# A change to a kernel

A Trainium2 kernel in raw Bass. Each change is traced through the code before it is run; then its result is given, and at the end why.

## The inputs

The reference program's inputs, by name, type and shape:

~~~text
x: float32 [2, 64, 256]
ctx_1024: float32 [2, 1024, 256]
mask_BxS2_bf1: bool [2, 1024]
L0_xattn_ln_x_g: float32 [256]
L0_xattn_ln_x_b: float32 [256]
L0_xattn_ln_l_g: float32 [256]
L0_xattn_ln_l_b: float32 [256]
L0_xattn_qn_g: float32 [64]
L0_xattn_kn_g: float32 [64]
L0_xattn_Wq: float32 [256, 1024]
L0_xattn_Wkv: float32 [256, 2048]
L0_xattn_Wout: float32 [1024, 256]
L0_xattn_bout: float32 [256]
L0_attn_ln_scale: float32 [256]
L0_attn_ln_bias: float32 [256]
L0_attn_qkv_kernel: float32 [256, 3, 1024]
L0_attn_out_kernel: float32 [1024, 256]
L0_ffn_proj: float32 [256, 16]
L0_ffn_C1: float32 [16, 128]
L0_ffn_Win1: float32 [257, 128]
L0_ffn_Wout1: float32 [1024, 128]
L0_ffn_C2: float32 [16, 128]
L0_ffn_Win2: float32 [1025, 128]
L0_ffn_Wout2: float32 [256, 128]
~~~

## The kernel

This version passes the check below. Parts that the changes do not touch are left out, as marked.

~~~python
from contextlib import ExitStack
import concourse.bass as bass
from concourse import mybir
F32 = mybir.dt.float32
F32R = mybir.dt.float32r
BF16 = mybir.dt.bfloat16
ACT = mybir.ActivationFunctionType
ALU = mybir.AluOpType
AX = mybir.AxisListType
P = 128
BIG = 3.0e38
def perceiver_layer(nc, x, ctx, mask, ln_x_g, ln_x_b, ln_l_g, ln_l_b, qn_g, kn_g, Wq, Wkv, Wout, bout,
                    ln_scale, ln_bias, qkv_kernel, out_kernel, proj, C1, Win1, Wout1, C2, Win2, Wout2, out):
    B, M, D = x.shape
    J = ctx.shape[1]
    INNER = Wq.shape[1]
    DH = qn_g.shape[0]
    H = INNER // DH
    DC = D // P
    G = H // 2
    NT = J // P
    KW = J + M
    NB = NT + 1
# ... lines 24 to 29 stand in the diff
    OC = O // P
    assert B * M == P and 2 * DH == P and R == P and D == 2 * P and KW == 1088 and B == 2
    x_rows = x.rearrange("b m d -> (b m) d")
    out_rows = out.rearrange("b m d -> (b m) d")
    ctx_tiles = ctx.rearrange("b (t p) d -> (b t) p d", p=P)
    wq_v = Wq.rearrange("(c p) n -> p c n", p=P)
# ... lines 36 to 39 left out
    with ExitStack() as stack:
        def sb(name, shape, dt=F32):
            return stack.enter_context(nc.sbuf_tensor(name, shape, dt))
        def sem(name):
            return stack.enter_context(nc.semaphore(name))
# ... lines 45 to 49 left out
        wkh = sb("wkh", [P, DC, INNER], F32R)
        wkl = sb("wkl", [P, DC, INNER], F32R)
        wvh = sb("wvh", [P, DC, INNER], F32R)
        wvl = sb("wvl", [P, DC, INNER], F32R)
        wraw = sb("wraw", [P, DC, INNER])
# ... lines 55 to 60 left out
        xth = sb("xth", [P, 2, DC, P], F32R)
        xtl = sb("xtl", [P, 2, DC, P], F32R)
        sk = sb("sk", [P, 2, INNER])
        qbd = sb("qbd", [P, UNITS, P])
        mbias = sb("mbias", [P, B, KW], BF16)
        rows = sb("rows", [P, 3, D])
        oT = sb("oT", [P, G, P])
        xb = sb("xb", [P, D])
# ... lines 69 to 72 left out
        small = sb("small", [P, 262])
        tsm = sb("tsm", [P, 192])
        warm = sb("warm", [P, 2])
# ... lines 76 to 83 stand in the diff
        gl = early(4, 0, D)
        bl = early(4, D, D)
# ... lines 86 to 91 stand in the diff
        rstd = small[:, 24:28]
        n2 = small[:, 28:60].rearrange("p (s n) -> p s n", s=2)
        sd = small[:, 60:92].rearrange("p (s n) -> p s n", s=2)
        rn = small[:, 92:124].rearrange("p (s n) -> p s n", s=2)
        nmax = small[:, 124:124 + UNITS]
        rsum = small[:, 140:140 + UNITS]
# ... lines 98 to 110 stand in the diff
        outk_sb = b0keys[:, DC * 3 * INNER:DC * 3 * INNER + G * D].rearrange("p (g n) -> p g n", g=G)
        wout_sb = wraw[:, :, :].rearrange("p c n -> p (c n)").rearrange("p (g n) -> p g n", g=G)
        wout1_sb = sk[:, 0, :].rearrange("p (c r) -> p c r", c=OC)
# ... lines 114 to 120 left out
        tail = {}
# ... lines 122 to 130 left out
        banks = stack.enter_context(nc.psum_tensor("banks", [P, 8, 512], F32))
        w_x = sem("w_x")
        w_k = [sem("w_k0"), sem("w_k1")]
        w_v = sem("w_v")
        w_q = sem("w_q")
        w_rows = sem("w_rows")
        w_gain = sem("w_gain")
        w_mask = sem("w_mask")
        ones_ready = sem("ones_ready")
        w_lrows = sem("w_lrows")
        z1_ready = sem("z1_ready")
# ... lines 142 to 144 left out
        zeroed = sem("zeroed")
        lat_mv = sem("lat_mv")
        lat_rs = sem("lat_rs")
        lat_hat = sem("lat_hat")
        ln_ready = sem("ln_ready")
# ... lines 150 to 153 left out
        wk_hi = sem("wk_hi")
        wk_lo = sem("wk_lo")
        wv_hi = sem("wv_hi")
        wv_lo = sem("wv_lo")
        mask_ready = sem("mask_ready")
# ... lines 159 to 164 left out
        xth_ready = sem("xth_ready")
        xtl_ready = sem("xtl_ready")
        lnT_ready = sem("lnT_ready")
        k_ps = sem("k_ps")
        sq_ready = sem("sq_ready")
        n2_ready = sem("n2_ready")
        sd_ready = sem("sd_ready")
        rnp_ready = sem("rnp_ready")
# ... lines 173 to 186 stand in the diff
        rinv_ready = sem("rinv_ready")
        pt_ps = sem("pt_ps")
# ... lines 189 to 199 left out
        t_mv = sem("t_mv")
        t_rs = sem("t_rs")
# ... lines 202 to 221 left out
        f_ready = sem("f_ready")
# ... lines 223 to 244 left out
        t_st = tsm[:, 0:6]
        t_mvv = tsm[:, 6:8]
        t_ve = tsm[:, 8:9]
        t_rstd = tsm[:, 9:10]
# ... lines 249 to 251 left out
        zraw = tsm[:, 58:74]
# ... lines 253 to 257 left out
        kk = tsm[:, 154:170]
        supp = tsm[:, 170:171]
# ... lines 260 to 271 stand in the diff
            return v.rearrange("(a d) -> a d", a=1).to_broadcast([P, D])
        def block_of(u, j):
            return sp2[:, u % 2, j * P:j * P + (P if j < NT else M)], (P if j < NT else M)
        T3 = [(0, 4), (4, 8), (8, NB)]
# ... lines 276 to 292 stand in the diff
            sp.dma_start(outk_sb, outk_v).then_inc(w_tail["outk"], 16)
# ... lines 294 to 300 stand in the diff
            sp.wait_ge(xnl_ready, B * NT)
            sp.dma_start(win1_sb, Win1[0:D, :].rearrange("(c p) r -> p c r", p=P)).then_inc(w_tail["ffn_b"], 16)
            sp.dma_start(wout2_sb, Wout2.rearrange("(c p) r -> p c r", p=P)).then_inc(w_tail["ffn_a"], 16)
            with nc.allow_non_contiguous_dma(reason="two bias columns"):
                sp.dma_start(bcols[:, 0:1], Win1[D:D + 1, :].rearrange("a r -> r a")).then_inc(w_tail["bias"], 16)
                sp.dma_start(bcols[:, 1:2], Win2[O:O + 1, :].rearrange("a r -> r a")).then_inc(w_tail["bias"], 16)
            sp.dma_start(rows[:, 0, :], row(ln_scale)).then_inc(w_tail["rows2"], 16)
            sp.dma_start(rows[:, 1, :], row(ln_bias)).then_inc(w_tail["rows2"], 16)
            sp.wait_ge(out_ready, 1)
            sp.dma_start(out_rows, tail["fo"]).then_inc(stored, 16)
            sp.wait_ge(stored, 16)
        @block.gpsimd
        def _(pool):
            own = [0]
            def link(ins):
# ... lines 316 to 323 stand in the diff
                rsqrt_var(mv[:, k % 4, :], ve[:, k % 4:k % 4 + 1], rstd[:, k % 4:k % 4 + 1], 1e-5).then_inc(rstd_ready, 1)
# ... lines 325 to 331 stand in the diff
                nc.gpsimd.tensor_tensor(xn[:, k % 2, :], xg[:, :], rows[:, 1, :], ALU.add).then_inc(xn_ready, 1)
                link(nc.gpsimd.tensor_tensor(xnh[:, k, :], xg[:, :], rows[:, 1, :], ALU.add))
                pool.wait_ge(xn_ready, k + 1)
                nc.gpsimd.tensor_tensor(xnl[:, k, :], xn[:, k % 2, :], xnh[:, k, :].bitcast(F32),
                                        ALU.subtract).then_inc(xnl_ready, 1)
            link(nc.gpsimd.memset(mhalf, -0.5))
# ... lines 338 to 369 stand in the diff
            nc.gpsimd.tensor_tensor(tail["dm"][:, M:P], ident[:, M:P], ident[:, 0:M], ALU.subtract)
# ... lines 371 to 379 stand in the diff
            def link(ins):
                own[0] += 1
                ins.then_inc(achain, 1)
# ... lines 383 to 416 stand in the diff
                    b, t = divmod(n - 1, NT)
                    if n == FA + 1 and h == 0:
                        act.wait_ge(lns_ready, 1)
                        act.wait_ge(mask_ready, 1)
                    ins = nc.scalar.activation(knT[:, b, 4 * h:4 * h + 4, t * P:(t + 1) * P],
                                               bank.rearrange("p (g j) -> p g j", g=4), ACT.Copy)
                ins.then_inc(kt_ready, 1)
# ... lines 424 to 444 left out
            def heads_out(u):
                b, g = divmod(u, G)
                act.wait_ge(o_ps, u + 1)
                for h in range(2):
                    last = nc.scalar.activation(oT[h * DH:(h + 1) * DH, g, b * M:(b + 1) * M],
                                                banks[h * DH:(h + 1) * DH, 7, h * M:(h + 1) * M], ACT.Copy)
                last.then_inc(o_ready, 1)
            def wk_high(h):
                act.wait_ge(w_k[h], 16)
                cols = slice(h * 512, (h + 1) * 512)
                nc.scalar.activation(wkh[:, :, cols], wraw[:, :, cols], ACT.Copy).then_inc(wk_hi, 1)
            act.wait_ge(ones_ready, 1)
# ... lines 457 to 513 stand in the diff
                probs_high(u, 2)
                if u + 1 < UNITS and u != G - 1:
                    exponentials(u + 1)
# ... lines 517 to 524 stand in the diff
                    act.wait_ge(w1T_ps, 1)
                    nc.scalar.activation(wout1T, banks[:, 0:2, :].rearrange("p a n -> p (a n)"), ACT.Copy)
                    nc.scalar.activation(wout2T, banks[:, 2, 0:D], ACT.Copy).then_inc(w1T_ready, 1)
# ... lines 528 to 534 left out
            for e in range(2):
                last = nc.scalar.activation(hq[:, :, e * M:(e + 1) * M], hps[:, :, M:P], ACT.Copy)
# ... lines 537 to 561 left out
        def _(dve):
            own = [0]
            def link(ins):
                own[0] += 1
                ins.then_inc(dchain, 1)
                dve.wait_ge(dchain, own[0])
            def stats(src, dst, tmp6):
                link(nc.vector.bn_stats(tmp6, src))
                return nc.vector.bn_aggr(dst, tmp6)
            def center(dst, src, mean, rs):
                return nc.vector.tensor_scalar(dst, src, mean, rs, ALU.subtract, ALU.mult)
            def tile_stats(k):
                dve.wait_ge(w_ctx[k % 4], 16 * (k // 4 + 1))
                if k >= 4:
                    dve.wait_ge(xhat_ready, k - 3)
                stats(raw[:, k % 4, :], mv[:, k % 4, :], st[:, k % 2, :]).then_inc(mv_ready, 1)
            def tile_center(k):
                dve.wait_ge(rstd_ready, k + 1)
                center(raw[:, k % 4, :], raw[:, k % 4, :], mv[:, k % 4, 0:1], rstd[:, k % 4:k % 4 + 1]).then_inc(xhat_ready, 1)
            def xt_low(n):
                dve.wait_ge(xth_ready, n + 1)
                if n == 0:
# ... lines 584 to 603 stand in the diff
                    dve.wait_ge(mask_ready, 1)
                if u >= 2:
# ... lines 606 to 612 left out
            def probs_low(u, c):
# ... lines 614 to 616 left out
                nc.vector.tensor_tensor(ptl[0:rows_, j0:j1, :], banks[0:rows_, 6, 0:(j1 - j0) * P].rearrange(
                    "p (j r) -> p j r", j=j1 - j0), pth[0:rows_, j0:j1, :].bitcast(F32), ALU.subtract).then_inc(ptl_ready, 1)
            def mixT_low(u):
                dve.wait_ge(uth_ready, u + 1)
                nc.vector.tensor_tensor(utl[:, :, :], banks[:, 7, D:2 * D].rearrange("p (c r) -> p c r", c=DC),
# ... lines 622 to 697 stand in the diff
                if u + 1 < UNITS and u != G - 1 and not keys:
                    logits_max(u + 1)
                probs_low(u, 2)
                if u + 1 < UNITS and u != G - 1 and keys:
                    logits_max(u + 1)
# ... lines 703 to 710 stand in the diff
                    logits_max(u + 1)
                if u + 1 < UNITS:
                    inverse_sum(u + 1)
            mixT_low(UNITS - 1)
            def norm(s, src, dst):
                stats(src, t_mvv, t_st).then_inc(t_mv, 1)
                dve.wait_ge(t_rs, s + 1)
                return center(dst, src, t_mvv[:, 0:1], t_rstd)
            dve.wait_ge(y_ps, 1)
# ... lines 720 to 730 stand in the diff
            link(nc.vector.tensor_tensor(tail["pr"], banks[:, 2:4, :].rearrange("p a n -> p (a n)"), tail["q2"], ALU.mult))
            nc.vector.tensor_reduce(logit, tail["pr"].rearrange("p (h d) -> p h d", d=DH), AX.X, ALU.add).then_inc(l_ready, 1)
            dve.wait_ge(dl_ps, 1)
            nc.vector.tensor_scalar(dmin, banks[:, 1, D:D + H], 0.0, None, ALU.min).then_inc(dl_ready, 1)
            nc.vector.tensor_scalar(dneg, banks[:, 1, D:D + H], -1.0, 0.0, ALU.mult, ALU.min).then_inc(dl_ready, 1)
# ... lines 736 to 740 left out
            nc.vector.tensor_tensor(tail["pr"].rearrange("p (h d) -> p h d", d=DH),
                                    banks[:, 6:8, :].rearrange("p a (h d) -> p (a h) d", d=DH),
                                    dmin.to_broadcast([P, H, DH]), ALU.mult).then_inc(w_ready, 1)
# ... lines 744 to 752 stand in the diff
            link(nc.vector.tensor_scalar(zz, zraw, zsort[:, 0:1], 0.5, ALU.subtract, ALU.mult))
            link(nc.vector.tensor_scalar(zrest, zsort, zsort[:, 0:1], 0.5, ALU.subtract, ALU.mult))
# ... lines 755 to 787 left out
        def _(pe):
            def transposes(dst, src, count, width=P, rows_=P):
                for i in range(count):
                    last = nc.tensor.transpose(dst[0:width, i * P:i * P + rows_], src(i), ident[0:rows_, 0:rows_])
                return last
            def norm_transposed(n):
                if n == 0:
                    pe.wait_ge(consts, 1)
                    pe.wait_ge(ln_ready, 1)
                    src = lnf
# ... lines 798 to 843 stand in the diff
                if part == 2:
                    ins.then_inc(s_ps, 1)
# ... lines 846 to 852 left out
            def mix(u):
# ... lines 854 to 858 left out
                for c, (j0, j1) in enumerate(T3):
                    pe.wait_ge(ptl_ready, 3 * u + c + 1)
                    for j in range(j0, j1):
# ... lines 862 to 864 left out
                        for i, (p_, x_) in enumerate(((pth, xh), (pth, xl), (ptl, xh))):
                            last = nc.tensor.matmul(banks[:, 7, 0:D], p_[0:r, j, :], x_, start=(j == 0 and i == 0),
                                                    stop=(j == NB - 1 and i == 2))
                last.then_inc(u_ps, 1)
            def mix_transposed(u):
                pe.wait_ge(un_ready, u + 1)
                transposes(banks[:, 7, D:2 * D], lambda c: un[:, c * P:(c + 1) * P], DC).then_inc(ut_ps, 1)
            def values(u):
# ... lines 873 to 924 stand in the diff
                if u > 0:
                    values(u - 1)
# ... lines 927 to 933 left out
                    logits(u + 1, 2)
                mix(u)
# ... lines 936 to 949 stand in the diff
            mix_transposed(UNITS - 1)
            values(UNITS - 1)
# ... lines 952 to 954 left out
            for g in range(G):
                last = nc.tensor.matmul(banks[:, 0, 0:D], oT[:, g, :], wout_sb[:, g, :], start=(g == 0), stop=(g == G - 1))
            last.then_inc(y_ps, 1)
# ... lines 958 to 1036 left out
~~~

## The check

Each version is built for the chip and then run in the instruction-level simulator with its race detector on. The run must end, and the outputs must be finite and agree with the reference within bounds. A version can fail by a data race, a semaphore race, a deadlock, NaN or inf, wrong values, a read of memory that it has not written, or a refusal by the build. The simulator fills memory that was never written with NaN and refuses most reads of bytes that still belong to an earlier tile.

## Change 1, to the kernel above

~~~diff
--- before.py
+++ after.py
@@ -24,6 +24,9 @@
     TILES = B * NT + 1
     UNITS = B * G
     FA = B * NT // 2
+    QI = 2
+    ITEMS_A = FA + 2
+    ITEMS = TILES + 1
     R = C1.shape[1]
     E = proj.shape[1]
     O = Wout1.shape[0]
@@ -76,8 +79,6 @@
         def early(g, at, width):
             return knT[:, 1, g, at:at + width]
         lat64 = early(0, 0, B * D)[0:M, :].rearrange("p (b d) -> p b d", b=B)
-        qsq = early(1, 0, INNER)
-        qn = early(2, 0, INNER)
         lnTf = early(3, 0, D).rearrange("p (c r) -> p c r", c=DC)
         lnf = early(3, D, D)
         lat = early(3, 2 * D, D)
@@ -86,6 +87,10 @@
         latg = early(4, 2 * D, D)
         wq_sb = knT[:, 1, 5:5 + DC, 0:INNER]
         mask8 = early(7, 0, B * J // 4).bitcast(mybir.dt.uint8).rearrange("p (b j) -> p b j", b=B)
+        def item(n):
+            return n if n < QI else n + 1
+        def tile(i):
+            return i if i < QI else i - 1
         st = small[:, 0:12].rearrange("p (s n) -> p s n", s=2)
         mv = small[:, 12:20].rearrange("p (s n) -> p s n", s=4)
         ve = small[:, 20:24]
@@ -98,13 +103,11 @@
         rinv = small[:, 156:156 + UNITS]
         mhalf = small[:, 172:188]
         qg = small[:, 188:192]
-        lst = small[:, 192:204].rearrange("p (s n) -> p s n", s=2)
-        lmv = small[:, 204:208].rearrange("p (s n) -> p s n", s=2)
-        lve = small[:, 208:210]
-        lrs = small[:, 210:212]
-        qn2 = small[:, 212:228]
-        qsd = small[:, 228:244]
-        qrn = small[:, 244:260]
+        lst = small[:, 192:198]
+        lmv = small[:, 198:200]
+        lve = small[:, 200:201]
+        lrs = small[:, 201:202]
+        mcol = small[:, 202:203]
         b0keys = knT[:, 0, :, :].rearrange("p g n -> p (g n)")
         b1keys = knT[:, 1, :, :].rearrange("p g n -> p (g n)")
         qkv_sb = b0keys[:, 0:DC * 3 * INNER].rearrange("p (c n) -> p c n", c=DC)
@@ -173,14 +176,7 @@
         kn_ready = sem("kn_ready")
         kt_ps = sem("kt_ps")
         kt_ready = sem("kt_ready")
-        q_ps = sem("q_ps")
-        qsq_ready = sem("qsq_ready")
-        qn2_ready = sem("qn2_ready")
-        qsd_ready = sem("qsd_ready")
-        qn_ready = sem("qn_ready")
-        qt_ps = sem("qt_ps")
         qg_ready = sem("qg_ready")
-        qbd_ready = sem("qbd_ready")
         s_ps = sem("s_ps")
         max_ready = sem("max_ready")
         exp_ready = sem("exp_ready")
@@ -260,12 +256,12 @@
         taus = tsm[:, 171:172]
         bcols = tsm[:, 172:174]
         tmp = tsm[:, 175:191]
-        def k_banks(n):
-            return 0 if n > FA or n % 2 == 0 else 3
+        def k_banks(i):
+            return 0 if i >= ITEMS_A or i % 2 == 0 else 3
         def t1_bank(n):
-            return 5 if n <= FA + 1 else 1
-        def t2_bank(n, h):
-            return 2 if h == 0 else (5 if n <= FA else 0)
+            return 1 if n > FA + 1 else (5 if n % 2 == 0 else 7)
+        def t2_bank(i, h):
+            return 2 if h == 0 else (6 if i < ITEMS_A else 0)
         block = stack.enter_context(nc.Block())
         logits_ps = banks[:, 3:6, :].rearrange("p a n -> p (a n)")[:, 0:KW]
         def row(v):
@@ -276,17 +272,33 @@
         @block.sync
         def _(sp):
             sp.dma_start(xb[:, :], x_rows).then_inc(w_x, 16)
+            sp.dma_start(gl, row(ln_l_g)).then_inc(w_lrows, 16)
+            sp.dma_start(bl, row(ln_l_b)).then_inc(w_lrows, 16)
             for k in range(B * NT):
                 if k >= 4:
                     sp.wait_ge(xn_ready, k - 3)
                 sp.dma_start(raw[:, k % 4, :], ctx_tiles[k]).then_inc(w_ctx[k % 4], 16)
+                if k == 0:
+                    sp.dma_start(rows[:, 0, :], row(ln_x_g)).then_inc(w_rows, 16)
+                    sp.dma_start(rows[:, 1, :], row(ln_x_b)).then_inc(w_rows, 16)
+                if k == 1:
+                    sp.dma_start(wq_sb, wq_v).then_inc(w_q, 16)
+                if k == 3:
+                    sp.dma_start(rows[:, 2, :], row(bout)).then_inc(w_rows, 16)
+                    for b in range(B):
+                        sp.dma_start(mask8[:, b, :], mask[b:b + 1, :].to_broadcast([P, J])).then_inc(w_mask, 16)
+                    with nc.allow_non_contiguous_dma(reason="four gain columns"):
+                        for i, g in enumerate((qn_g, kn_g)):
+                            for h in range(2):
+                                sp.dma_start(qg[h * DH:(h + 1) * DH, i:i + 1],
+                                             g.rearrange("(d a) -> d a", a=1)).then_inc(w_gain, 16)
                 if k == 4:
                     sp.wait_ge(ln_ready, 1)
                     for b in range(B):
                         sp.dma_start(lat64[:, b, :], lnf[b * M:(b + 1) * M, :]).then_inc(w_lat, 16)
                     sp.wait_ge(wk_lo, 2)
                     sp.dma_start(wraw[:, :, :], wkv_v[:, :, INNER:2 * INNER]).then_inc(w_v, 16)
-            sp.wait_ge(wv_lo, 1)
+            sp.wait_ge(wv_lo, 2)
             sp.dma_start(wout_sb, wout_v).then_inc(w_tail["wout"], 16)
             sp.wait_ge(s_ps, G)
             sp.dma_start(qkv_sb, qkv_v).then_inc(w_tail["qkv"], 16)
@@ -294,7 +306,7 @@
             sp.dma_start(cw[0:E, 0:R], C1).then_inc(w_tail["c"], 16)
             sp.dma_start(cw[0:E, R:2 * R], C2).then_inc(w_tail["c"], 16)
             sp.dma_start(proj_sb, proj.rearrange("(c p) e -> p c e", p=P)).then_inc(w_tail["c"], 16)
-            sp.wait_ge(kt_ps, 2 * TILES)
+            sp.wait_ge(kt_ps, 2 * ITEMS)
             sp.dma_start(wout1_sb, Wout1.rearrange("(c p) r -> p c r", p=P)).then_inc(w_tail["ffn_a"], 16)
             sp.dma_start(win2_sb, Win2[0:O, :].rearrange("(c p) r -> p c r", p=P)).then_inc(w_tail["ffn_b"], 16)
             sp.wait_ge(xt_ps, TILES)
@@ -316,8 +328,8 @@
                 own[0] += 1
                 ins.then_inc(pchain, 1)
                 pool.wait_ge(pchain, own[0])
-            def rsqrt_var(mean_var, var_eps, dst, eps):
-                link(nc.gpsimd.tensor_scalar(var_eps, mean_var[:, 1:2], 1.0, eps, ALU.mult, ALU.add))
+            def rsqrt_var(mean_var, var_eps, dst, eps, scale=1.0):
+                link(nc.gpsimd.tensor_scalar(var_eps, mean_var[:, 1:2], scale, eps, ALU.mult, ALU.add))
                 return nc.gpsimd.tensor_tensor(dst, var_eps, mhalf[:, 0:1], ALU.pow)
             def tile_rstd(k):
                 pool.wait_ge(mv_ready, k + 1)
@@ -325,7 +337,7 @@
             def tile_norm(k):
                 pool.wait_ge(xhat_ready, k + 1)
                 if k == 0:
-                    pool.wait_ge(w_rows, 48)
+                    pool.wait_ge(w_rows, 32)
                 link(nc.gpsimd.tensor_tensor(xg[:, :], raw[:, k % 4, :], rows[:, 0, :], ALU.mult))
                 if k >= 2:
                     pool.wait_ge(xt_ps, k)
@@ -338,32 +350,32 @@
             link(nc.gpsimd.memset(ident[:, :], 0.0))
             nc.gpsimd.affine_select(out=ident[:, :], in_=ident[:, :], compare_op=ALU.not_equal, fill=1.0, base=0,
                                     pattern=[[-1, P]], channel_multiplier=1).then_inc(consts, 1)
-            for s in range(2):
-                pool.wait_ge(lat_mv, s + 1)
-                rsqrt_var(lmv[:, s, :], lve[:, s:s + 1], lrs[:, s:s + 1], 1e-5).then_inc(lat_rs, 1)
-                tile_rstd(s)
+            nc.gpsimd.memset(mcol, -BIG)
+            pool.wait_ge(lat_mv, 1)
+            rsqrt_var(lmv, lve, lrs, 1e-10, 1.0 + 1e-5).then_inc(lat_rs, 1)
+            tile_rstd(0)
             nc.gpsimd.memset(mbias[:, :, J:KW], 0.0)
             tile_norm(0)
-            nc.gpsimd.memset(qbd[:, :, :], 0.0).then_inc(zeroed, 1)
-            tile_rstd(2)
-            tile_norm(1)
-            for n in range(TILES):
-                if n > FA:
-                    pool.wait_ge(n2_ready, n + 1)
-                    nc.gpsimd.tensor_tensor(rn[:, n % 2, :], n2[:, n % 2, :], mhalf, ALU.pow).then_inc(rnp_ready, 1)
-                if n + 2 < B * NT:
-                    tile_norm(n + 2)
-                if n + 3 < B * NT:
-                    tile_rstd(n + 3)
-                if n == 3:
+            tile_rstd(1)
+            for i in range(ITEMS):
+                if i >= ITEMS_A:
+                    pool.wait_ge(n2_ready, i + 1)
+                    nc.gpsimd.tensor_tensor(rn[:, i % 2, :], n2[:, i % 2, :], mhalf, ALU.pow).then_inc(rnp_ready, 1)
+                if i + 1 < B * NT:
+                    tile_norm(i + 1)
+                if i + 2 < B * NT:
+                    tile_rstd(i + 2)
+                if i == 1:
+                    nc.gpsimd.memset(qbd[:, :, :], 0.0).then_inc(zeroed, 1)
                     pool.wait_ge(w_gain, 64)
                     link(nc.gpsimd.tensor_tensor(qg[:, 2:3], qg[:, 0:1], qg[:, 1:2], ALU.mult))
                     nc.gpsimd.tensor_scalar(qg[:, 3:4], qg[:, 2:3], DH ** -0.5, 0.0, ALU.mult, ALU.add).then_inc(qg_ready, 1)
-                if n == 5:
+                if i == 5:
                     pool.wait_ge(w_lat, 16 * B)
                     link(nc.gpsimd.tensor_copy(lnh[:, :, :], lat64))
                     nc.gpsimd.tensor_tensor(lnl[:, :, :], lat64, lnh[:, :, :].bitcast(F32),
                                             ALU.subtract).then_inc(lns_ready, 1)
+            pool.wait_ge(w_rows, 48)
             nc.gpsimd.tensor_tensor(xb[:, :], xb[:, :], rows[:, 2, :], ALU.add).then_inc(xb_ready, 1)
             pool.wait_ge(s_ps, UNITS)
             nc.gpsimd.tensor_tensor(tail["dm"][:, 0:M], ident[:, 0:M], ident[:, M:P], ALU.subtract)
@@ -371,9 +383,9 @@
             nc.gpsimd.tensor_tensor(tail["sel"], ident[:, 0:M], ident[:, M:P], ALU.add).then_inc(dsel_ready, 1)
             nc.gpsimd.iota(kk, pattern=[[1, E]], base=1, channel_multiplier=0,
                            allow_small_or_imprecise_dtypes=True).then_inc(ks_ready, 1)
-            for s, eps in enumerate((1e-5, 1e-6, 1e-5, 1e-5)):
+            for s, (eps, scale) in enumerate(((1e-11, 1.0 + 1e-6), (1e-5, 1.0), (1e-5, 1.0))):
                 pool.wait_ge(t_mv, s + 1)
-                rsqrt_var(t_mvv, t_ve, t_rstd, eps).then_inc(t_rs, 1)
+                rsqrt_var(t_mvv, t_ve, t_rstd, eps, scale).then_inc(t_rs, 1)
         @block.scalar
         def _(act):
             own = [0]
@@ -383,34 +395,32 @@
                 act.wait_ge(achain, own[0])
             for h in range(2):
                 act.dma_start(wraw[:, :, h * 512:(h + 1) * 512], wkv_v[:, :, h * 512:(h + 1) * 512]).then_inc(w_k[h], 16)
-            act.dma_start(rows[:, 0, :], row(ln_x_g)).then_inc(w_rows, 16)
-            act.dma_start(rows[:, 1, :], row(ln_x_b)).then_inc(w_rows, 16)
-            act.dma_start(gl, row(ln_l_g)).then_inc(w_lrows, 16)
-            act.dma_start(bl, row(ln_l_b)).then_inc(w_lrows, 16)
-            act.dma_start(rows[:, 2, :], row(bout)).then_inc(w_rows, 16)
-            for b in range(B):
-                act.dma_start(mask8[:, b, :], mask[b:b + 1, :].to_broadcast([P, J])).then_inc(w_mask, 16)
-            act.dma_start(wq_sb, wq_v).then_inc(w_q, 16)
-            with nc.allow_non_contiguous_dma(reason="four gain columns"):
-                for i, g in enumerate((qn_g, kn_g)):
-                    for h in range(2):
-                        act.dma_start(qg[h * DH:(h + 1) * DH, i:i + 1], g.rearrange("(d a) -> d a", a=1)).then_inc(w_gain, 16)
             def xt_high(n):
                 act.wait_ge(xt_ps, n + 1)
                 if n >= 2:
-                    act.wait_ge(k_ps, 2 * (n - 1))
+                    act.wait_ge(k_ps, 2 * item(n - 2) + 2)
                 nc.scalar.activation(xth[:, n % 2, :, :], banks[:, t1_bank(n), 0:D].rearrange("p (c r) -> p c r", c=DC),
                                      ACT.Copy).then_inc(xth_ready, 1)
-            def squares(n, h):
-                act.wait_ge(k_ps, 2 * n + h + 1)
-                if n >= 2:
-                    act.wait_ge(kt_ps, 2 * (n - 1))
-                nc.scalar.activation(sk[:, n % 2, h * 512:(h + 1) * 512], banks[:, k_banks(n) + h, :],
+            def squares(i, h):
+                act.wait_ge(k_ps, 2 * i + h + 1)
+                if i >= 2:
+                    act.wait_ge(kt_ps, 2 * (i - 1))
+                nc.scalar.activation(sk[:, i % 2, h * 512:(h + 1) * 512], banks[:, k_banks(i) + h, :],
                                      ACT.Square).then_inc(sq_ready, 1)
-            def keys_out(n, h):
-                act.wait_ge(kt_ps, 2 * n + h + 1)
-                bank = banks[:, t2_bank(n, h), :]
-                if n == 0:
+            def keys_out(i, h):
+                act.wait_ge(kt_ps, 2 * i + h + 1)
+                bank = banks[:, t2_bank(i, h), :]
+                n = tile(i)
+                if i == QI:
+                    act.wait_ge(qg_ready, 1)
+                    act.wait_ge(zeroed, 1)
+                    pairs = qbd[:, :, :].rearrange("p (b g) i -> p b g i", b=B)
+                    for e in range(2):
+                        e0, e1 = e * DH, (e + 1) * DH
+                        ins = nc.scalar.activation(
+                            pairs[e0:e1, :, 4 * h:4 * h + 4, e * M:(e + 1) * M],
+                            bank[e0:e1, :].rearrange("p (g b i) -> p b g i", g=4, b=B), ACT.Copy, scale=qg[e0:e1, 3:4])
+                elif n == 0:
                     ins = nc.scalar.activation(knT[:, :, 4 * h:4 * h + 4, J:KW],
                                                bank.rearrange("p (g b i) -> p b g i", g=4, b=B), ACT.Copy)
                 else:
@@ -457,57 +467,46 @@
             nc.scalar.activation(warm[:, 1:2], warm[:, 0:1], ACT.Sqrt)
             wk_high(0)
             xt_high(0)
-            wk_high(1)
             nc.scalar.activation(lnTf, banks[:, t1_bank(0), 0:D].rearrange("p (c r) -> p c r", c=DC),
                                  ACT.Copy).then_inc(lnT_ready, 1)
-            for n in range(FA + 1):
-                xt_high(n + 1)
-                squares(n, 0)
-                squares(n, 1)
-                if n == 2:
-                    for h in range(2):
-                        act.wait_ge(q_ps, h + 1)
-                        nc.scalar.activation(qsq[:, h * 512:(h + 1) * 512], banks[:, 6 + h, :], ACT.Square).then_inc(qsq_ready, 1)
-                if n == 3:
-                    act.wait_ge(qn2_ready, 1)
-                    nc.scalar.activation(qsd, qn2, ACT.Sqrt).then_inc(qsd_ready, 1)
-                if n == 5:
-                    act.wait_ge(qg_ready, 1)
-                    act.wait_ge(zeroed, 1)
-                    pairs = qbd[:, :, :].rearrange("p (b g) i -> p b g i", b=B)
-                    for h in range(2):
-                        act.wait_ge(qt_ps, h + 1)
-                        for e in range(2):
-                            e0, e1 = e * DH, (e + 1) * DH
-                            last = nc.scalar.activation(
-                                pairs[e0:e1, :, 4 * h:4 * h + 4, e * M:(e + 1) * M],
-                                banks[e0:e1, 6 + h, :].rearrange("p (g b i) -> p b g i", g=4, b=B),
-                                ACT.Copy, scale=qg[e0:e1, 3:4])
-                    last.then_inc(qbd_ready, 1)
-                act.wait_ge(n2_ready, n + 1)
-                nc.scalar.activation(sd[:, n % 2, :], n2[:, n % 2, :], ACT.Sqrt).then_inc(sd_ready, 1)
-                if n >= 1:
-                    keys_out(n - 1, 0)
-                    keys_out(n - 1, 1)
-            keys_out(FA, 0)
-            keys_out(FA, 1)
-            act.wait_ge(w_v, 16)
-            nc.scalar.activation(wvh[:, :, :], wraw[:, :, :], ACT.Copy).then_inc(wv_hi, 1)
+            wk_high(1)
+            xt_high(1)
+            for i in range(ITEMS_A):
+                if i >= 2:
+                    keys_out(i - 2, 0)
+                    keys_out(i - 2, 1)
+                squares(i, 0)
+                squares(i, 1)
+                act.wait_ge(n2_ready, i + 1)
+                nc.scalar.activation(sd[:, i % 2, :], n2[:, i % 2, :], ACT.Sqrt).then_inc(sd_ready, 1)
+                if i + 2 != QI and i + 2 <= ITEMS_A:
+                    xt_high(tile(i + 2))
+                if i == 4:
+                    act.wait_ge(w_mask, 32)
+                    nc.scalar.activation(mbias[:, :, 0:J], mask8, ACT.Identity, bias=mcol, scale=BIG).then_inc(mask_ready, 1)
+                if i in (6, 7):
+                    act.wait_ge(w_v, 16)
+                    cols = slice((i - 6) * 512, (i - 5) * 512)
+                    nc.scalar.activation(wvh[:, :, cols], wraw[:, :, cols], ACT.Copy).then_inc(wv_hi, 1)
+            nc.scalar.activation(warm[:, 1:2], warm[:, 0:1], ACT.Exp)
+            keys_out(ITEMS_A - 2, 0)
+            keys_out(ITEMS_A - 2, 1)
+            squares(ITEMS_A, 0)
+            keys_out(ITEMS_A - 1, 0)
+            keys_out(ITEMS_A - 1, 1)
+            squares(ITEMS_A, 1)
             exponentials(0)
             for u in range(UNITS):
                 n = FA + 1 + u
-                if u == 0:
-                    squares(n, 0)
-                    squares(n, 1)
-                else:
+                if u > 0:
                     mix_out(u - 1)
                 probs_high(u, 0)
                 if 0 < u and n < TILES:
-                    squares(n, 0)
+                    squares(item(n), 0)
                 if u > 0:
                     mixT_high(u - 1)
                 if 0 < u and n < TILES:
-                    squares(n, 1)
+                    squares(item(n), 1)
                 probs_high(u, 1)
                 if u > 0:
                     heads_out(u - 1)
@@ -517,8 +516,8 @@
                 if n + 1 < TILES:
                     xt_high(n + 1)
                 if n < TILES:
-                    keys_out(n, 0)
-                    keys_out(n, 1)
+                    keys_out(item(n), 0)
+                    keys_out(item(n), 1)
                 if u == G - 1:
                     exponentials(u + 1)
                 if u == UNITS - 2:
@@ -584,20 +583,20 @@
                     dve.wait_ge(lnT_ready, 1)
                 nc.vector.tensor_tensor(xtl[:, n % 2, :, :], banks[:, t1_bank(n), 0:D].rearrange("p (c r) -> p c r", c=DC),
                                         xth[:, n % 2, :, :].bitcast(F32), ALU.subtract).then_inc(xtl_ready, 1)
-            def key_norm2(n, h):
-                dve.wait_ge(sq_ready, 2 * n + h + 1)
-                link(nc.vector.tensor_reduce(n2[:, n % 2, 8 * h:8 * h + 8],
-                                             sk[:, n % 2, h * 512:(h + 1) * 512].rearrange("p (h d) -> p h d", d=DH),
+            def key_norm2(i, h):
+                dve.wait_ge(sq_ready, 2 * i + h + 1)
+                link(nc.vector.tensor_reduce(n2[:, i % 2, 8 * h:8 * h + 8],
+                                             sk[:, i % 2, h * 512:(h + 1) * 512].rearrange("p (h d) -> p h d", d=DH),
                                              AX.X, ALU.add))
-            def key_clamp(n):
-                nc.vector.tensor_scalar(n2[:, n % 2, :], n2[:, n % 2, :], 1.0 / DH, 1e-16, ALU.mult, ALU.max).then_inc(n2_ready, 1)
-            def key_scale(n, h):
-                if n > FA:
-                    dve.wait_ge(rnp_ready, n - FA)
+            def key_clamp(i):
+                nc.vector.tensor_scalar(n2[:, i % 2, :], n2[:, i % 2, :], 1.0 / DH, 1e-16, ALU.mult, ALU.max).then_inc(n2_ready, 1)
+            def key_scale(i, h):
+                if i >= ITEMS_A:
+                    dve.wait_ge(rnp_ready, i - ITEMS_A + 1)
                 nc.vector.tensor_tensor(
-                    sk[:, n % 2, h * 512:(h + 1) * 512].rearrange("p (h d) -> p h d", d=DH),
-                    banks[:, k_banks(n) + h, :].rearrange("p (h d) -> p h d", d=DH),
-                    rn[:, n % 2, 8 * h:8 * h + 8].to_broadcast([P, 8, DH]), ALU.mult).then_inc(kn_ready, 1)
+                    sk[:, i % 2, h * 512:(h + 1) * 512].rearrange("p (h d) -> p h d", d=DH),
+                    banks[:, k_banks(i) + h, :].rearrange("p (h d) -> p h d", d=DH),
+                    rn[:, i % 2, 8 * h:8 * h + 8].to_broadcast([P, 8, DH]), ALU.mult).then_inc(kn_ready, 1)
             def logits_max(u):
                 dve.wait_ge(s_ps, u + 1)
                 if u == 0:
@@ -622,76 +621,60 @@
                                         uth[:, :, :].bitcast(F32), ALU.subtract).then_inc(utl_ready, 1)
             nc.vector.memset(warm[:, 0:1], 1.0).then_inc(ones_ready, 1)
             dve.wait_ge(w_x, 16)
-            stats(xb[:, :], lmv[:, 0, :], lst[:, 0, :]).then_inc(lat_mv, 1)
+            stats(xb[:, :], lmv, lst).then_inc(lat_mv, 1)
             dve.wait_ge(lat_mv, 1)
+            dve.wait_ge(w_lrows, 32)
+            nc.vector.scalar_tensor_tensor(latg, xb[:, :], lmv[:, 0:1], gl, ALU.subtract, ALU.mult).then_inc(lat_hat, 1)
             tile_stats(0)
+            dve.wait_ge(lat_hat, 1)
             dve.wait_ge(lat_rs, 1)
-            link(center(lat, xb[:, :], lmv[:, 0, 0:1], lrs[:, 0:1]))
-            stats(lat, lmv[:, 1, :], lst[:, 1, :]).then_inc(lat_mv, 1)
-            dve.wait_ge(lat_mv, 2)
+            nc.vector.scalar_tensor_tensor(lnf, latg, lrs, bl, ALU.mult, ALU.add).then_inc(ln_ready, 1)
+            tile_center(0)
             tile_stats(1)
-            dve.wait_ge(lat_rs, 2)
-            dve.wait_ge(w_lrows, 32)
-            link(nc.vector.scalar_tensor_tensor(latg, lat, lmv[:, 1, 0:1], gl, ALU.subtract, ALU.mult))
-            nc.vector.scalar_tensor_tensor(lnf, latg, lrs[:, 1:2], bl, ALU.mult, ALU.add).then_inc(ln_ready, 1)
-            tile_center(0)
             def wk_low(h):
                 dve.wait_ge(wk_hi, h + 1)
                 cols = slice(h * 512, (h + 1) * 512)
                 nc.vector.tensor_tensor(wkl[:, :, cols], wraw[:, :, cols], wkh[:, :, cols].bitcast(F32),
                                         ALU.subtract).then_inc(wk_lo, 1)
+            def wv_low(h):
+                dve.wait_ge(wv_hi, h + 1)
+                cols = slice(h * 512, (h + 1) * 512)
+                nc.vector.tensor_tensor(wvl[:, :, cols], wraw[:, :, cols], wvh[:, :, cols].bitcast(F32),
+                                        ALU.subtract).then_inc(wv_lo, 1)
             wk_low(0)
             xt_low(0)
             wk_low(1)
-            tile_stats(2)
-            tile_center(1)
-            for n in range(FA + 1):
-                xt_low(n + 1)
-                tile_center(n + 2)
-                key_norm2(n, 0)
-                key_norm2(n, 1)
-                key_clamp(n)
-                tile_stats(n + 3)
-                if n == 3:
-                    for h in range(2):
-                        dve.wait_ge(qsq_ready, h + 1)
-                        link(nc.vector.tensor_reduce(qn2[:, 8 * h:8 * h + 8], qsq[:, h * 512:(h + 1) * 512].rearrange(
-                            "p (h d) -> p h d", d=DH), AX.X, ALU.add))
-                    nc.vector.tensor_scalar(qn2, qn2, 1.0 / DH, 1e-16, ALU.mult, ALU.max).then_inc(qn2_ready, 1)
-                if n == 4:
-                    dve.wait_ge(qsd_ready, 1)
-                    link(nc.vector.reciprocal(qrn, qsd))
-                    for h in range(2):
-                        nc.vector.tensor_tensor(
-                            qn[:, h * 512:(h + 1) * 512].rearrange("p (h d) -> p h d", d=DH),
-                            banks[:, 6 + h, :].rearrange("p (h d) -> p h d", d=DH),
-                            qrn[:, 8 * h:8 * h + 8].to_broadcast([P, 8, DH]), ALU.mult).then_inc(qn_ready, 1)
-                dve.wait_ge(sd_ready, n + 1)
-                link(nc.vector.reciprocal(rn[:, n % 2, :], sd[:, n % 2, :]))
-                key_scale(n, 0)
-                key_scale(n, 1)
-                if n == 1:
-                    dve.wait_ge(w_mask, 32)
-                    nc.vector.tensor_scalar(mbias[:, :, 0:J], mask8, 1.0, BIG, ALU.subtract, ALU.mult).then_inc(mask_ready, 1)
+            xt_low(1)
+            for i in range(ITEMS_A):
+                key_norm2(i, 0)
+                key_norm2(i, 1)
+                key_clamp(i)
+                tile_center(i + 1)
+                dve.wait_ge(sd_ready, i + 1)
+                link(nc.vector.reciprocal(rn[:, i % 2, :], sd[:, i % 2, :]))
+                key_scale(i, 0)
+                key_scale(i, 1)
+                if i + 2 != QI and i + 2 <= ITEMS_A:
+                    xt_low(tile(i + 2))
+                tile_stats(i + 2)
+            key_norm2(ITEMS_A, 0)
+            key_norm2(ITEMS_A, 1)
+            key_clamp(ITEMS_A)
             logits_max(0)
-            dve.wait_ge(wv_hi, 1)
-            nc.vector.tensor_tensor(wvl[:, :, :], wraw[:, :, :], wvh[:, :, :].bitcast(F32), ALU.subtract).then_inc(wv_lo, 1)
+            wv_low(0)
+            wv_low(1)
             inverse_sum(0)
             for u in range(UNITS):
                 n = FA + 1 + u
                 keys = n < TILES
-                if keys and u == 0:
-                    key_norm2(n, 0)
-                    key_norm2(n, 1)
-                    key_clamp(n)
                 probs_low(u, 0)
                 if keys and u > 0:
-                    key_norm2(n, 0)
+                    key_norm2(item(n), 0)
                 if u > 0:
                     mixT_low(u - 1)
                 if keys and u > 0:
-                    key_norm2(n, 1)
-                    key_clamp(n)
+                    key_norm2(item(n), 1)
+                    key_clamp(item(n))
                 probs_low(u, 1)
                 if keys and n + 2 < B * NT:
                     tile_center(n + 2)
@@ -703,8 +686,8 @@
                 if keys and n + 3 < B * NT:
                     tile_stats(n + 3)
                 if keys:
-                    key_scale(n, 0)
-                    key_scale(n, 1)
+                    key_scale(item(n), 0)
+                    key_scale(item(n), 1)
                 if n + 1 < TILES:
                     xt_low(n + 1)
                 if u == G - 1:
@@ -720,11 +703,11 @@
             dve.wait_ge(xb_ready, 1)
             nc.vector.tensor_tensor(tail["x1"], banks[:, 0, 0:D], xb[:, :], ALU.add).then_inc(x1_ready, 1)
             dve.wait_ge(x1_ready, 1)
-            link(norm(0, tail["x1"], tail["t0"]))
-            stats(tail["t0"], t_mvv, t_st).then_inc(t_mv, 1)
-            dve.wait_ge(t_rs, 2)
+            stats(tail["x1"], t_mvv, t_st).then_inc(t_mv, 1)
+            dve.wait_ge(t_mv, 1)
             dve.wait_ge(w_tail["rows2"], 32)
-            link(nc.vector.scalar_tensor_tensor(tail["t1"], tail["t0"], t_mvv[:, 0:1], rows[:, 0, :], ALU.subtract, ALU.mult))
+            link(nc.vector.scalar_tensor_tensor(tail["t1"], tail["x1"], t_mvv[:, 0:1], rows[:, 0, :], ALU.subtract, ALU.mult))
+            dve.wait_ge(t_rs, 1)
             nc.vector.scalar_tensor_tensor(tail["t0"], tail["t1"], t_rstd, rows[:, 1, :], ALU.mult, ALU.add).then_inc(h_ready, 1)
             dve.wait_ge(q2_ready, 1)
             dve.wait_ge(k2_ps, 1)
@@ -744,9 +727,9 @@
             dve.wait_ge(y2_ps, 1)
             nc.vector.tensor_tensor(tail["x2"], banks[:, 0, 0:D], tail["x1"], ALU.add).then_inc(x2_ready, 1)
             dve.wait_ge(x2_ready, 1)
-            norm(2, tail["x2"], tail["t0"]).then_inc(f_ready, 1)
+            norm(1, tail["x2"], tail["t0"]).then_inc(f_ready, 1)
             dve.wait_ge(e_ps, 1)
-            link(norm(3, banks[:, 2, 0:E], zraw))
+            link(norm(2, banks[:, 2, 0:E], zraw))
             link(nc.vector.max(zsort[:, 0:8], zraw))
             link(nc.vector.match_replace(zrest, zsort[:, 0:8], zraw, -BIG))
             link(nc.vector.max(zsort[:, 8:16], zrest))
@@ -798,46 +781,49 @@
                 else:
                     pe.wait_ge(xn_ready, n)
                     src = xn[:, (n - 1) % 2, :]
-                if n == 1:
-                    pe.wait_ge(xtl_ready, 1)
+                if n > FA + 1:
+                    pe.wait_ge(kn_ready, 2 * item(n - 1) + 2)
+                elif n >= 2:
+                    pe.wait_ge(xtl_ready, n - 1)
                     pe.wait_ge(lnT_ready, 1)
-                elif n <= FA + 1:
-                    pe.wait_ge(xtl_ready, n)
-                    if n >= 3:
-                        pe.wait_ge(kt_ready, 2 * n - 4)
-                else:
-                    pe.wait_ge(kn_ready, 2 * n)
                 transposes(banks[:, t1_bank(n), :], lambda c: src[:, c * P:(c + 1) * P], DC).then_inc(xt_ps, 1)
-            def keys(n, h):
-                pe.wait_ge(xtl_ready, n + 1)
-                if n == 0:
-                    pe.wait_ge(wk_lo, h + 1)
-                if n > FA + 1:
-                    pe.wait_ge(kt_ready, 2 * n)
-                elif n >= 2:
-                    pe.wait_ge(kn_ready, 2 * (n - 1) if n <= FA else 2 * n)
-                dst = banks[:, k_banks(n) + h, :]
+            def project(i, h):
+                if i >= ITEMS_A + 1:
+                    pe.wait_ge(kt_ready, 2 * i)
+                elif i >= 2:
+                    pe.wait_ge(kn_ready, 2 * (i - 1))
+                dst = banks[:, k_banks(i) + h, :]
                 cols = slice(h * 512, (h + 1) * 512)
-                steps = [(a, w, c) for c in range(DC) for a, w in ((xth, wkh), (xth, wkl), (xtl, wkh))]
-                for i, (a, w, c) in enumerate(steps):
-                    last = nc.tensor.matmul(dst, a[:, n % 2, c, :], w[:, c, cols], start=(i == 0), stop=(i == len(steps) - 1))
+                if i == QI:
+                    pe.wait_ge(lnT_ready, 1)
+                    pe.wait_ge(w_q, 16)
+                    for c in range(DC):
+                        last = nc.tensor.matmul(dst, lnTf[:, c, :], wq_sb[:, c, cols], start=(c == 0), stop=(c == DC - 1))
+                    last.then_inc(k_ps, 1)
+                    return
+                n = tile(i)
+                pe.wait_ge(xth_ready, n + 1)
+                if i == 0:
+                    pe.wait_ge(wk_hi, h + 1)
+                for k, (a, w) in enumerate(((xth, wkh), (xth, wkl), (xtl, wkh))):
+                    if k == 1 and i == 0:
+                        pe.wait_ge(wk_lo, h + 1)
+                    if k == 2:
+                        pe.wait_ge(xtl_ready, n + 1)
+                    for c in range(DC):
+                        last = nc.tensor.matmul(dst, a[:, n % 2, c, :], w[:, c, cols], start=(k == 0 and c == 0),
+                                                stop=(k == 2 and c == DC - 1))
                 last.then_inc(k_ps, 1)
-            def keys_transposed(n, h):
-                pe.wait_ge(kn_ready, 2 * n + h + 1)
-                if h == 0:
-                    if n > 0:
-                        pe.wait_ge(kt_ready, 2 * n - 1)
-                elif n <= FA:
-                    pe.wait_ge(xtl_ready, min(n + 3, FA + 2))
-                    if n == FA:
-                        pe.wait_ge(kt_ready, 2 * n)
-                transposes(banks[:, t2_bank(n, h), :],
-                           lambda i: sk[:, n % 2, (4 * h + i) * P:(4 * h + i + 1) * P], 4).then_inc(kt_ps, 1)
+            def keys_transposed(i, h):
+                pe.wait_ge(kn_ready, 2 * i + h + 1)
+                if i > 0 and (h == 0 or i < ITEMS_A):
+                    pe.wait_ge(kt_ready, 2 * i - 1 + h)
+                transposes(banks[:, t2_bank(i, h), :],
+                           lambda j: sk[:, i % 2, (4 * h + j) * P:(4 * h + j + 1) * P], 4).then_inc(kt_ps, 1)
             def logits(u, part):
                 b, g = divmod(u, G)
                 if part == 0:
-                    pe.wait_ge(qbd_ready, 1)
-                    pe.wait_ge(kt_ready, 2 * (FA + 1) if b == 0 else 2 * TILES)
+                    pe.wait_ge(kt_ready, 2 * ITEMS_A if b == 0 else 2 * ITEMS)
                     pe.wait_ge(max_ready, u)
                 c0, c1 = ((0, 512), (512, 1024), (1024, KW))[part]
                 ins = nc.tensor.matmul(banks[:, 3 + part, 0:c1 - c0], qbd[:, u, :], knT[:, b, g, c0:c1], start=True, stop=True)
@@ -873,52 +859,38 @@
                 g = u % G
                 pe.wait_ge(utl_ready, u + 1)
                 if u == 0:
-                    pe.wait_ge(wv_lo, 1)
+                    pe.wait_ge(wv_lo, 2)
                 steps = [(w, a, c) for c in range(DC) for w, a in ((wvh, uth), (wvl, uth), (wvh, utl))]
                 for i, (w, a, c) in enumerate(steps):
                     last = nc.tensor.matmul(banks[:, 7, 0:P], w[:, c, g * P:(g + 1) * P], a[:, c, :], start=(i == 0),
                                             stop=(i == len(steps) - 1))
                 last.then_inc(o_ps, 1)
             norm_transposed(0)
-            for n in range(FA + 1):
-                norm_transposed(n + 1)
-                keys(n, 0)
-                keys(n, 1)
-                if n == 2:
-                    pe.wait_ge(lnT_ready, 1)
-                    pe.wait_ge(w_q, 16)
-                    for h in range(2):
-                        for c in range(DC):
-                            last = nc.tensor.matmul(banks[:, 6 + h, :], lnTf[:, c, :], wq_sb[:, c, h * 512:(h + 1) * 512],
-                                                    start=(c == 0), stop=(c == DC - 1))
-                        last.then_inc(q_ps, 1)
-                if n == 5:
-                    pe.wait_ge(qn_ready, 2)
-                    for h in range(2):
-                        transposes(banks[:, 6 + h, :], lambda i: qn[:, (4 * h + i) * P:(4 * h + i + 1) * P], 4).then_inc(qt_ps, 1)
-                if n >= 1:
-                    keys_transposed(n - 1, 0)
-                    keys_transposed(n - 1, 1)
-            keys_transposed(FA, 0)
-            keys_transposed(FA, 1)
+            for i in range(ITEMS_A + 1):
+                if i + 1 != QI and i < ITEMS_A:
+                    norm_transposed(tile(i + 1))
+                if i >= 2:
+                    keys_transposed(i - 2, 0)
+                    keys_transposed(i - 2, 1)
+                project(i, 0)
+                project(i, 1)
+            keys_transposed(ITEMS_A - 1, 0)
+            keys_transposed(ITEMS_A - 1, 1)
             for part in range(3):
                 logits(0, part)
             for u in range(UNITS):
                 n = FA + 1 + u
                 has_keys = n < TILES
                 ahead = u + 1 < UNITS and u != G - 1
-                if has_keys and u == 0:
-                    keys(n, 0)
-                    keys(n, 1)
                 probs_transposed(u, 0)
                 if has_keys and u > 0:
-                    keys(n, 0)
+                    project(item(n), 0)
                 if not has_keys and ahead:
                     logits(u + 1, 0)
                 if u > 0:
                     mix_transposed(u - 1)
                 if has_keys and u > 0:
-                    keys(n, 1)
+                    project(item(n), 1)
                 probs_transposed(u, 1)
                 if not has_keys and ahead:
                     logits(u + 1, 1)
@@ -936,14 +908,14 @@
                 if n + 1 < TILES:
                     norm_transposed(n + 1)
                 if has_keys:
-                    keys_transposed(n, 0)
-                    keys_transposed(n, 1)
+                    keys_transposed(item(n), 0)
+                    keys_transposed(item(n), 1)
                 if u == G - 1:
                     for part in range(3):
                         logits(u + 1, part)
                 if u == UNITS - 3:
                     pe.wait_ge(w_tail["ffn_a"], 32)
-                    pe.wait_ge(kt_ready, 2 * TILES)
+                    pe.wait_ge(kt_ready, 2 * ITEMS)
                     transposes(banks[:, 0, :], lambda i: wout1_sb[:, i, :], 4)
                     transposes(banks[:, 1, :], lambda i: wout1_sb[:, 4 + i, :], 4)
                     transposes(banks[:, 2, :], lambda i: wout2_sb[:, i, :], 2).then_inc(w1T_ps, 1)
~~~

### Trace

1. Hunks in order.
 - Constants: QI=2, ITEMS_A=FA+2, ITEMS=TILES+1. With KW=1088, M=64, J=1024: NT=8, TILES=17, FA=8, ITEMS_A=10, ITEMS=18.
 - `qsq`, `qn` dropped; `item`/`tile` map key tiles past slot 2. `small` gets single `lmv`, `lrs`, `mcol` (column 202). Six q semaphores go.
 - Banks: `k_banks` 0/3 by parity, `t1_bank` 5/7, `t2_bank` 2/6, then 0, 1, 2 after phase A.
 - SP takes the `gl`, `bl`, `rows`, `wq`, mask and gain loads; `wv_lo` wait becomes 2.
 - Pool: one latent rsqrt, `mcol` memset, `w_rows` waits 32 then 48, shorter tail rsqrt list.
 - ACT: query becomes item 2, mask by `Identity`, `wvh` in halves, Exp warm-up.
 - DVE: merged norms, reordered loop, `wv_low(h)`. PE: `project`, new waits.

2. Merged norms. Two norms give (v+e1)^-½·(v/(v+e1)+e2)^-½ = (v(1+e2)+e1·e2)^-½. The latents use 1+1e-5 and 1e-10; the tail uses 1+1e-6 and 1e-11. Both match. Tail waits are then `t_rs` 1, 2, 3 through `norm(1)`, `norm(2)`, against three pool trips. The arithmetic closes.

3. Mask. Formerly (m-1)·BIG; now BIG·m + `mcol` with `mcol`=-BIG, so m=1 gives 0 and m=0 gives -BIG, below the bf16 maximum. Who writes `mcol` before ACT reads it at i=4? Pool's memset has no increment, but later pool work feeds `xn_ready`, PE and `xt_ps`, which ACT awaited. The Trainium skill states that each Q7 core is strict FIFO and an instruction completes when all eight cores have, so a later completion covers the memset on every core.

4. Transposed inputs. `norm_transposed(n)` writes bank 5 for even n, 7 for odd n up to 9. n=0 and n=1 find fresh banks. n=2 waits `xtl_ready` 1 and `lnT_ready`, covering both readers of bank 5. n=9 waits `xtl_ready` 8, meaning tile 7, bank 7's last user. `xt_low` follows `xth_ready`, so ACT and DVE do not read one bank together; for tile 0 `lnT_ready` covers the second ACT read. n=10 uses bank 1 and waits `kn_ready` 22, after item 10's scale.

5. `xth` slots. `xt_high(2)` waits `k_ps` 2 (item 0); `xt_high(10)` waits 2·item(8)+2=20, item 9. The projection that read the slot has finished in both.

6. Projection banks. Item 2 waits `kn_ready` 2, so item 0 left banks 0 and 1. Item 10 waits 18, so item 8 left them. Item 11 waits `kt_ready` 22, so item 10's transpose left bank 0. DVE scales only after `sd` or `rnp`, which follow both Square reads.

7. Key transposes. For i up to 9, h=0 waits `kt_ready` 2i-1 and h=1 waits 2i: exactly the previous reader of banks 2 and 6. For i=10, h=1 has no `kt_ready` wait, but bank 0 was released by `kn_ready` 22. Logits wait `kt_ready` 20; item 9's scale precedes that, and tile 8's `xt_low` on bank 5 precedes item 9's scale on DVE.

8. Query. The removed `qbd_ready` wait is replaced by `kt_ready` 20, which includes item 2's two increments. `keys_out` waits `qg_ready` and `zeroed`. `wq_sb` and `lnTf` lie in batch 1 key space; tile 9 overwrites it only after ACT has waited item 2's `k_ps`. `mask8` is guarded by `mask_ready`, `lat64` by `lns_ready`.

9. Could it deadlock? First trips: DVE center 0 needs rstd 0, available after `lat_rs`; norm 0 feeds PE n=1; `wk_high(1)` precedes `xt_high(1)`, which `wk_low(1)` does not need. At i=2 PE runs n=2 (`xn_ready` 2), key transposes of item 0, then project 2; ACT runs `keys_out(0)` before `squares(2)`, in that order. Middle, i=5: pool waits `w_lat`, issued by SP at k=4 after `wk_lo` 2. Last, i=9: center 10 needs rstd 10, issued at pool i=8 after stats 10 at DVE i=8. Pool i=10 provides `rn` before `tile_norm(11)` waits `xt_ps` 11. No cycle appears.

10. `wraw`. Both halves are read under `w_v` 16; SP overwrites after `wv_lo` 2, and `values(0)` waits 2. All readers are counted.

11. `w_rows`. Three DMAs increment it by 16: `rows[:, 0, :]` and `rows[:, 1, :]` at k=0, `rows[:, 2, :]` at k=3. Before, pool waited `pool.wait_ge(w_rows, 48)`, the full sum. Now `tile_norm(0)` has `pool.wait_ge(w_rows, 32)`. Is the third DMA held back until that wait has passed?

12. SP waits only from `if k >= 4:` on. At k=0 to 3 nothing waits, so the bout row is issued while the first two may still be in flight. Its 16 increments can make up part of 32. For example, some of the bout row's increments, added to those of the gain and bias rows, can meet the wait with part of the bias row not landed.

13. Does one SP queue order them? The Trainium skill says DMA completion is not FIFO per issuing engine, and that two DMAs in flight sharing one semaphore can satisfy a wait before the earlier data has landed. Queue order therefore does not close it. Pool would then read `rows[:, 0, :]` or `rows[:, 1, :]` early, with no other wait guarding them.

14. Other grouped DMA waits outside `w_tail`: `w_lrows` 32 of 32, `w_mask` 32 of 32, `w_gain` 64 of 64, `w_lat` 32 of 32. `w_k` has one semaphore per half, and each `w_ctx` slot is reissued only after `xn_ready`. Only `w_rows` 32 is a partial count with a further unordered increment.

15. Weighing. Bank rotation, item mapping and formulas hold in the printed lines. The fault is the wait for 32 on a semaphore that three unordered DMAs raise. The ambiguity is present on every schedule, since SP never waits before the third issue, and it is met at pool's first `tile_norm`. The forecast is a semaphore race report; the remaining doubt is whether the detector treats one queue's increments as ordered.

Verdict before the run: it fails with a semaphore race (chance of passing: 27 in 100).

### Result

The version failed with a semaphore race.

~~~text
SemaphoreRace: Pool (I-141) waits for semaphore $105 w_rows >= 32, which can be met by SP (I-56) (incremented it to 16), SP (I-57) (incremented it to 32) and also by SP (I-57) (incremented it to 32), SP (I-62) (incremented it to 48): on hardware the wait may pass after either.
~~~

## Trying a fix

Steps 11 to 13 found it: Pool's I-141 is `tile_norm(0)`'s wait for 32, SP's I-56 and I-57 load gain and bias rows, and I-62, reaching 48, loads the `bout` row. The third increment must follow the wait; SP's `xn_ready` wait at k=4 supplies that order.

~~~diff
--- before.py
+++ after.py
@@ -285,5 +285,4 @@
                     sp.dma_start(wq_sb, wq_v).then_inc(w_q, 16)
                 if k == 3:
-                    sp.dma_start(rows[:, 2, :], row(bout)).then_inc(w_rows, 16)
                     for b in range(B):
                         sp.dma_start(mask8[:, b, :], mask[b:b + 1, :].to_broadcast([P, J])).then_inc(w_mask, 16)
@@ -294,4 +293,5 @@
                                              g.rearrange("(d a) -> d a", a=1)).then_inc(w_gain, 16)
                 if k == 4:
+                    sp.dma_start(rows[:, 2, :], row(bout)).then_inc(w_rows, 16)
                     sp.wait_ge(ln_ready, 1)
                     for b in range(B):
~~~

At k=4 SP has waited `xn_ready` 1, which Pool raises in `tile_norm(0)` after its wait for 32. The bout increment is thus ordered after that wait, and the later wait for 48 still counts all three loads. No cycle arises, because `tile_norm(0)` needs no bout row. The remaining risk is a second fault that stopped execution had hidden, in the rotated banks, the `mcol` read or left-out lines. Chance of passing: 82 in 100.

The patched version passed the check.

The pass confirms the repair in the check; the patched version was not run on a chip. The patch cures the fault: Pool's first wait can now count only the gain and bias rows, and its later wait still demands all three loads. It gives up issuing the `bout` load before the first tile is normalised, an order that a separate semaphore would not need. The sentence that the third increment must follow the wait is too strict: an increment ordered after the two counted ones would also be safe. Mask and gain loads stay at `k == 3`.

## Why change 1 failed

The rule that decides the case is in the Trainium skill: completion is not FIFO per issuing engine, and DMAs in flight on one semaphore can fill each other's count. Before the change `pool.wait_ge(w_rows, 48)` demanded all three loads, so their order did not matter. With the lower count a chip could let Pool multiply or add with a row not yet landed; not run.

The trace in hindsight. The trace's forecast was right, for the right cause; steps 11 to 13 decided it. Recounted: `xn_ready`, `kn_ready` 22, `kt_ready` 20, `k_ps` 20, `xt_ps` 11 and both merged norm constants agree with the code. Two side remarks are false, and neither bears on the verdict. Step 1 counts six removed q semaphores, but the diff removes seven, `qbd_ready` among them. Step 9 says the `w_lat` loads are issued after `wk_lo` 2, but SP issues them after `sp.wait_ge(ln_ready, 1)` and only then waits `wk_lo` 2, for the `w_v` load. The result settles the doubt in step 15: the checker does not take one queue's increments as ordered. The patched version keeps the bank rotation, item mapping and mask lines that steps 3 to 10 cleared.

To carry over. For a wait on a semaphore that several DMAs raise, count every DMA whose increment is ordered neither after the wait nor after the increments that the wait counts: a wait below their full sum names no particular load, even on one queue.
